# A change to a kernel

A Trainium2 kernel in raw Bass. Each change is traced through the code before it is run; then its result is given, and at the end why.

## The inputs

The reference program's inputs, by name, type and shape:

~~~text
L0_attn_a_x: float32 [4, 512, 256]
L0_attn_a_log_decay: float32 [16]
L0_attn_a_Wq: float32 [256, 256]
L0_attn_a_Wk: float32 [256, 256]
L0_attn_a_Wv: float32 [256, 256]
L0_attn_a_Wo: float32 [256, 256]
L0_attn_a_Wg1: float32 [256, 16]
L0_attn_a_Wg2: float32 [16, 256]
L0_attn_a_norm_w: float32 [256]
L0_attn_b_Wq: float32 [256, 256]
L0_attn_b_Wk: float32 [256, 64]
L0_attn_b_Wv: float32 [256, 64]
L0_attn_b_Wout: float32 [256, 256]
L0_ffn_gate_weight: float32 [32, 256]
L0_ffn_gate_up_proj: float32 [32, 192, 256]
L0_ffn_down_proj: float32 [32, 256, 96]
~~~

## The kernel

This version passes the check below. Parts that the changes do not touch are left out, as marked.

~~~python
from contextlib import ExitStack, contextmanager
import concourse.bass as bass
import numpy as np
from concourse import mybir
F32 = mybir.dt.float32
F32R = mybir.dt.float32r
I32 = mybir.dt.int32
U32 = mybir.dt.uint32
ALU = mybir.AluOpType
ACT = mybir.ActivationFunctionType
AX = mybir.AxisListType
P = 128
B, N, D = 4, 512, 256
TT = N // P
NT = B * TT
# ... lines 16 to 25 left out
ROW = D + 2 * E
ROOM = NT * P + P
# ... lines 28 to 31 left out
STORED = DUMMY + E * P
# ... lines 33 to 36 left out
TILES = NT * RANKS + E
COVERED[-1] = TILES
PHASES = ((1, 24), (2, 28), (3, TILES - 52))
WIDE = E * 2 * INTER
AREA = 4 * TT * H * HD + TT * QKV + 3 * 4 * TT * KV * HD
PASSES = (("hi", "hi"), ("hi", "lo"), ("lo", "hi"))
@contextmanager
def signals(nc):
    given = []
    def sem(name):
        given.append(nc.alloc_semaphore(name))
        return given[-1]
    yield sem
    nc.clear_and_free_semaphores(given)
    nc.all_engine_barrier()
class Area:
    def __init__(self, nc, ctx, name, columns):
        ctx.enter_context(nc.sbuf_tensor(name, [P, columns], F32))
        self.nc, self.name, self.end = nc, name, nc.sbuf_base
        self.start = self.end - 4 * columns
class Placer:
    def __init__(self, area, use, at=None):
        self.area, self.use, self.at = area, use, area.start if at is None else at
    def take(self, name, shape, dt):
        size = int(np.prod(shape[1:])) * 4
        v = self.area.nc.alloc_sbuf_tensor_at(f"{self.use}_{name}", shape, dt, offset=self.at)
        self.at += (size + 31) // 32 * 32
        assert self.at <= self.area.end
        return v
def loaded_parts(nc, ctx, name, shape):
    hi = ctx.enter_context(nc.sbuf_tensor(f"{name}_hi", shape, F32R))
    area = Area(nc, ctx, f"{name}_area", int(np.prod(shape[1:])))
    return Parts(hi, Placer(area, name).take("lo", shape, F32R)), Placer(area, name).take("raw", shape, F32)
class Steps:
    def __init__(self, eng, sem, base=0):
        self.eng, self.sem, self.base, self.n = eng, sem, base, 0
# ... lines 73 to 75 left out
    def settle(self):
        self.eng.wait_ge(self.sem, self.base + self.n)
class Parts:
    def __init__(self, hi, lo):
        self.hi, self.lo = hi, lo
    def __getitem__(self, i):
        return Parts(self.hi[i], self.lo[i])
def product(nc, out, stationary, moving, start, stop):
    pairs = [(s, m, sp, mp) for s, m in zip(stationary, moving) for sp, mp in PASSES]
    for i, (s, m, sp, mp) in enumerate(pairs):
        last = nc.tensor.matmul(out, s.hi if sp == "hi" else s.lo, m.hi if mp == "hi" else m.lo,
# ... lines 87 to 93 stand in the diff
    HT2 = TT // 2
    W = HT2 * P
    STEPS_AHEAD = UNITS // 2
    DRAIN = 11
    FINAL = 2 * QUADS + 2
    BY_ACT = 36
    SPREAD = ((0, 1), (2,), (4,), (5,), (6,), (3,), (7,), (8,), (9, 11), (10,), (12,), (13, 14), (15,), (16,))
    SPREAD_LAST = ((0, 1), (2,), (4,), (5,), (6,), (3,), (7,), (8,), (), (9, 11), (10,), (), (12,), (13,))
    PLACED = 11
# ... lines 103 to 109 stand in the diff
            return signal(f"a_{n}")
        def parts(n, shape):
            return Parts(sb(n + "_hi", shape, F32R), sb(n + "_lo", shape, F32R))
        def weight(n, shape):
            return loaded_parts(nc, ctx, f"a_{n}", shape)
        until_projected = Placer(area, "a_hi")
        w_qkv_hi = until_projected.take("w_qkv", [P, KD, 3 * D], F32R)
        split_at = until_projected.at
        w_qkv = Parts(w_qkv_hi, until_projected.take("w_qkv_lo", [P, KD, 3 * D], F32R))
        w_qkv_raw = Placer(area, "a_raw", split_at).take("w_qkv", [P, KD, 3 * D], F32)
# ... lines 120 to 159 left out
        norm = Norm(nc, sb, signal, "a_ln", xn, HT2)
# ... lines 161 to 177 left out
        y_ready, y_added = sem("y_ready"), sem("y_added")
        bank_front, banks_route, bank_y, bank_turned = 0, [ps[:, 1, :]] * 4, 2, 3
        bank_s, bank_o, bank_kv = 4, 6, 7
        ident_loaded = sem("ident_loaded")
        early = [(w_qkv, w_qkv_raw, d["Wqkv"]), (w_g1, w_g1_raw, d["Wg1"])]
        late = [(w_o, w_o_raw, d["Wo"])]
# ... lines 184 to 190 stand in the diff
            return not isinstance(chunk, int) or 0 <= chunk < NT
        def first(b):
            return isinstance(b, int) and b == 0
        def last(b):
            return isinstance(b, int) and b == B - 1
        def batches(body):
            for b in range(B):
                body(b)
        def steps_at(unit):
            for f in range(B - 1):
                at, table = unit - (f + 1) * UNITS - FINAL, SPREAD_LAST if f == B - 2 else SPREAD
                if 0 <= at < len(table):
                    for step in table[at]:
                        yield step, f
# ... lines 205 to 217 left out
        def scatters_at(unit):
            for k in range(sent_until(unit), sent_until(unit + 1)):
                yield k // routing.ALL, k % routing.ALL
            at = 2 * (unit - B * UNITS - 2 * QUADS)
            if 0 <= at < IN_DRAIN:
                yield B - 2, at
                yield B - 2, at + 1
# ... lines 225 to 233 left out
        def x_half(g, h, b):
            return X[:, bass.ds(b * TT + h * HT2, HT2), :]
        def split_loaded(eng, loads, loaded):
            eng.wait_ge(loaded, 16 * len(loads))
            for w, raw, _ in loads:
                nc.scalar.copy(w.hi[:, :, :], raw[:, :, :]).then_inc(w_hi_done, 1)
        def split_rest(eng, loads, before):
            for i, (w, raw, _) in enumerate(loads):
                eng.wait_ge(w_hi_done, before + i + 1)
                nc.vector.tensor_tensor(w.lo[:, :, :], raw[:, :, :], w.hi[:, :, :].bitcast(F32),
                                        ALU.subtract).then_inc(w_lo_done, 1)
        @block.sync
        def _(sp):
            first_loads(sp, 0)
            sp.dma_start(ident[:, :], d["ident"]).then_inc(ident_loaded, 16)
# ... lines 249 to 254 left out
            first_loads(sp, 1)
            sp.wait_ge(kv_sb, NT)
            load_down(sp)
        @block.tensor
        def _(pe):
            def project(s, g):
                x = [xt[:, k, :] for k in range(KD)]
                front, alone = front_of(s, g), isinstance(g, int) and g == 0
                if s == 1:
                    if some(g):
                        pe.wait_ge(kv_sb, HT2 * g)
                    for k in range(KD):
                        norm.turn(pe, g, k, ident, front[:, k * W:(k + 1) * W])
# ... lines 268 to 348 left out
            def finish(n, q, b):
# ... lines 350 to 356 left out
                if q == 1 and exists(c - 1):
# ... lines 358 to 360 left out
                    for j in range(QUADS):
                        ins = nc.tensor.transpose(ps[:, bank_turned, j * P:(j + 1) * P],
                                                  o_t[:, (n - 1) % 2, j * P:(j + 1) * P], ident[:, :])
                    ins.then_inc(o_turned, 1)
                if q == 3 and exists(c - 2):
                    pe.wait_ge(normed, c - 1)
                    if some(c - 2):
                        pe.wait_ge(y_added, c - 2)
                    for k in range(KD):
                        ins = nc.tensor.transpose(ps[:, bank_y, k * P:(k + 1) * P],
                                                  og_norm[:, k * P:(k + 1) * P], ident[:, :])
                    ins.then_inc(og_turned, 1)
            def body(b):
# ... lines 374 to 387 left out
            def route(unit):
                for step, f in steps_at(unit):
                    if (step, f) == (0, 0):
                        pe.wait_ge(tables_loaded, 16 * routing.TABLES)
# ... lines 392 to 397 left out
            batches(body)
# ... lines 399 to 402 left out
        @block.scalar
        def _(act):
# ... lines 405 to 462 left out
            def body(b):
# ... lines 464 to 489 left out
            batches(body)
# ... lines 491 to 493 left out
        @block.gpsimd
        def _(pool):
# ... lines 496 to 513 left out
            def body(b):
# ... lines 515 to 523 left out
            def route(unit):
                for f, k in scatters_at(unit):
                    routing.scatter(pool, f, k, xs_dram)
# ... lines 527 to 536 left out
            batches(body)
# ... lines 538 to 540 left out
        @block.vector
        def _(dve):
# ... lines 543 to 592 left out
            def finish(n, q, b):
# ... lines 594 to 598 left out
                if q == 2 and exists(c - 3):
                    dve.wait_ge(y_ready, c - 2)
                    x = X[:, bass.ds(c - 3, 1), :]
                    nc.vector.tensor_tensor(x, x, ps[:, bank_y, D:2 * D][:, None, :], ALU.add).then_inc(y_added, 1)
# ... lines 603 to 620 left out
                if q == 3 and exists(c - 1):
                    dve.wait_ge(sq_ready, c)
                    nc.vector.tensor_reduce(ss[:, :], sq[:, :].rearrange("p (h e) -> p h e", e=HD),
                                            AX.X, ALU.add).then_inc(ss_ready, 1)
# ... lines 625 to 628 left out
            def route(unit):
                for step, f in steps_at(unit):
                    if step == 0:
                        dve.wait_ge(y_added, TT * (f + 1))
                    if (step, f) == (0, 0):
                        dve.wait_ge(tables_loaded, 16 * routing.TABLES)
                    routing.vector(dve, step, f, banks_route)
            def body(b):
                for u in range(UNITS):
# ... lines 638 to 649 left out
                    if u % STEPS_AHEAD == STEPS_AHEAD - 1 and not last(b):
                        if first(b) and u < STEPS_AHEAD:
                            dve.wait_ge(x_loaded[1], 16)
# ... lines 653 to 657 left out
            dve.wait_ge(x_loaded[0], 16)
# ... lines 659 to 667 left out
            nc.vector.tensor_tensor(decay[:, :, :], decay[:, :, :], causal[:, None, :].broadcast_to([P, H, P]),
                                    ALU.mult).then_inc(decay_done, 1)
            dve.wait_ge(decay_done, 1)
            split_rest(dve, late, len(early))
            batches(body)
# ... lines 673 to 678 stand in the diff
            return take(f"{name}_{n}", shape, F32)
        def sem(n):
            return signal(f"{name}_{n}")
        self.nc, self.xn, self.tiles = nc, xn, tiles
        self.steps = 2 * tiles + 1
        self.stats = sb("stats", [P, tiles, 6])
        self.mean_var = sb("mean_var", [P, tiles, 2])
        self.eps = sb("eps", [P, tiles])
        self.var_eps = sb("var_eps", [P, tiles])
        self.root = sb("root", [P, tiles])
        self.rstd = sb("rstd", [P, tiles])
        self.root_ready = sem("root_ready")
        self.var_ready, self.rstd_ready = sem("var_ready"), sem("rstd_ready")
        self.xn_ready, self.turned = sem("xn_ready"), sem("turned")
        self.hi_ready, self.lo_ready = sem("hi_ready"), sem("lo_ready")
    def exponent(self, eng):
        self.nc.gpsimd.memset(self.root[:, :], -0.5).then_inc(self.root_ready, 1)
        eng.wait_ge(self.root_ready, 1)
    def statistics(self, eng, steps, f, x):
# ... lines 698 to 707 left out
    def invert(self, eng, f):
        eng.wait_ge(self.var_ready, f + 1)
        self.nc.gpsimd.tensor_tensor(self.rstd[:, :], self.var_eps[:, :], self.root[:, :],
                                     ALU.pow).then_inc(self.rstd_ready, 1)
    def scale(self, eng, f, x):
        if not (isinstance(f, int) and f == 0):
            eng.wait_ge(self.turned, KD * f)
        eng.wait_ge(self.rstd_ready, f + 1)
# ... lines 716 to 718 left out
    def turn(self, eng, f, k, ident, bank):
        eng.wait_ge(self.xn_ready, self.tiles * (f + 1))
        for t in range(self.tiles):
            ins = self.nc.tensor.transpose(bank[:, t * P:(t + 1) * P], self.xn[:, t, k * P:(k + 1) * P],
                                           ident[:, :])
        ins.then_inc(self.turned, 1)
    def high(self, eng, f, k, xt, bank):
        eng.wait_ge(self.turned, KD * f + k + 1)
        self.nc.scalar.copy(xt.hi[:, k, :], bank[:, 0:self.tiles * P]).then_inc(self.hi_ready, 1)
    def low(self, eng, f, k, xt, bank):
        eng.wait_ge(self.hi_ready, KD * f + k + 1)
        self.nc.vector.tensor_tensor(xt.lo[:, k, :], bank[:, 0:self.tiles * P], xt.hi[:, k, :].bitcast(F32),
                                     ALU.subtract).then_inc(self.lo_ready, 1)
    def wait_low(self, eng, f, k):
        eng.wait_ge(self.lo_ready, KD * f + k + 1)
class Tables:
    def __init__(self, nc, sb):
        self.upper = sb("upper", [P, P])
        self.ones = sb("ones", [P, P])
        self.w_r = sb("w_r", [P, KD, E])
        self.pad_rows = sb("pad_rows", [P, ROW])
        self.iota = sb("iota", [P, 2])
        self.shift = sb("shift", [P, 2])
        self.dummy = sb("dummy_row", [P, 2])
        self.first = sb("first", [P, E])
        self.expert = sb("expert", [P, CLASSES * E])
        self.first_row = sb("first_row", [P, E])
        self.carry = sb("carry", [P, E])
        self.slot = sb("slot", [P, TT])
class Routing:
# ... lines 749 to 754 left out
    def __init__(self, nc, take, signal, name, X, ident, tables, rows, xt, tab, pads, index):
        def sb(n, shape, dt=F32):
            return take(f"{name}_{n}", shape, dt)
        def sem(n):
            return signal(f"{name}_{n}")
        self.nc, self.X, self.ident, self.tables = nc, X, ident, tables
# ... lines 761 to 790 left out
        self.before = sb("before", [P, TT + 1, E])
        self.place = self.found
        self.placed8 = self.cum
        self.count = sb("count", [P, 2, E])
# ... lines 795 to 819 left out
        self.counted, self.listed, self.padded = sem("counted"), sem("listed"), sem("padded")
# ... lines 821 to 848 left out
    def tensor(self, pe, step, f, banks, apart=False):
        nc, ps = self.nc, banks
        if step in (4, 5):
            k = step - 4
            if k == 0:
                pe.wait_ge(self.xn_ready, TT * (f + 1))
                if f >= 1:
                    pe.wait_ge(self.counted, f)
            elif not apart:
                pe.wait_ge(self.xt_ready, KD * f + 1)
            for t in range(TT):
                ins = nc.tensor.transpose(ps[k][:, t * P:(t + 1) * P], self.x_rows(f)[:, t, k * P:(k + 1) * P],
                                          self.ident[:, :])
            ins.then_inc(self.turned, 1)
        if step == 6:
            pe.wait_ge(self.xt_ready, KD * (f + 1))
            for k in range(KD):
                for t in range(TT):
                    ins = nc.tensor.matmul(ps[2][t * E:(t + 1) * E, 0:P], self.tables.w_r[:, k, :],
                                           self.xt[:, k, t * P:(t + 1) * P], start=(k == 0), stop=(k == KD - 1),
                                           skip_group_check=True)
            ins.then_inc(self.rows_ready, 1)
        if step == self.TURN_LOGITS:
            pe.wait_ge(self.rows_sb, f + 1)
            nc.tensor.transpose(ps[2][:, P:2 * P], self.logit_rows[:, :], self.ident[:, :]).then_inc(self.logit_ready, 1)
        if step == 11:
            pe.wait_ge(self.chosen_ready, f + 1)
            out = ps[3][:, 0:TT * E]
            nc.tensor.matmul(out, self.tables.upper[:, :], self.chosen[:, :, :], start=True, stop=False)
            nc.tensor.matmul(out, self.tables.ones[:, :], self.before[:, 0:TT, :], start=False, stop=True)
            nc.tensor.matmul(ps[3][:, TT * E:(TT + 1) * E], self.tables.ones[:, :], self.before[:, TT, :],
                             start=True, stop=True)
            nc.tensor.matmul(ps[3][:, (TT + 1) * E:(TT + 2) * E], self.tables.ones[:, :], self.before[:, TT // 2, :],
                             start=True, stop=True).then_inc(self.pos_ready, 1)
    def scalar(self, act, step, f, banks):
        nc = self.nc
        if step in (4, 5):
# ... lines 886 to 894 left out
    def vector(self, dve, step, f, banks):
# ... lines 896 to 900 left out
        if step == 0:
            for t in range(TT):
                steps(nc.vector.bn_stats(self.stats[:, t, :], self.X[:, f * TT + t, :]))
# ... lines 904 to 909 left out
        if step == 2:
# ... lines 911 to 914 left out
            for t in range(TT):
                nc.vector.tensor_scalar(rows[:, t, 0:D], self.X[:, f * TT + t, :], self.mean_var[:, t, 0:1],
                                        self.rstd[:, t:t + 1], ALU.subtract, ALU.mult).then_inc(self.xn_ready, 1)
        if step == self.TURN_LOGITS:
            dve.wait_ge(self.logit_ready, f + 1)
            logit = banks[2][:, P:P + TT * E].rearrange("p (t e) -> p t e", e=E)
            steps(nc.vector.tensor_reduce(self.top[:, :], logit, AX.X, ALU.max))
# ... lines 922 to 924 left out
        if step == 7:
            dve.wait_ge(self.const_set, self.CONSTANTS)
            dve.wait_ge(self.exp_done, f + 1)
            steps(nc.vector.tensor_reduce(self.den[:, :], self.ex[:, :, :], AX.X, ALU.add))
# ... lines 929 to 936 left out
        if step == 8:
# ... lines 938 to 955 left out
            nc.vector.tensor_reduce(self.total[:, :], self.best[:, :, :], AX.X,
# ... lines 957 to 977 left out
        if step == 10:
# ... lines 979 to 984 left out
            steps(nc.vector.tensor_reduce(self.mass[:, :], self.kept[:, :, :], AX.X, ALU.add))
# ... lines 986 to 997 left out
        if step == 12:
# ... lines 999 to 1002 left out
            nc.vector.tensor_copy(self.count[:, :, :],
# ... lines 1004 to 1011 left out
            if f == B - 1:
                dve.wait_ge(self.counted, f + 1)
                nc.vector.tensor_scalar(self.pads[:, :], self.count[:, 0, :], -1.0, None, ALU.add).then_inc(self.padded, 1)
# ... lines 1015 to 1017 left out
        for n, (after, tiles) in enumerate(PHASES):
            if after == f and step in (14, 15, 16):
                self.list_tiles(dve, step, n, tiles)
    def tiles_of(self, steps, dst, count, more):
        nc = self.nc
        steps(nc.vector.tensor_scalar(self.counts[:, 0, :], count, float(more), None, ALU.add))
# ... lines 1024 to 1029 left out
    def count_tiles(self, dve, f):
# ... lines 1031 to 1034 left out
        steps(nc.vector.tensor_tensor(self.real[:, :, :], self.count[:, :, :],
# ... lines 1036 to 1044 left out
    def list_tiles(self, dve, step, n, tiles):
# ... lines 1046 to 1048 left out
        final = n == len(PHASES) - 1
# ... lines 1050 to 1091 left out
        if step == 16:
            steps(nc.vector.tensor_tensor(both(self.le), both(self.own),
                                          tables.expert[:, None, 0:Q * E].broadcast_to([P, 2, Q * E]), ALU.mult))
            steps(nc.vector.tensor_reduce(self.valid[:, :], both(self.own), AX.X, ALU.add))
            steps.settle()
            steps(nc.vector.tensor_reduce(self.eid[:, :], both(self.le), AX.X, ALU.add))
            steps(nc.vector.tensor_tensor(both(self.own), both(self.own), twice(self.ahead), ALU.mult))
            steps.settle()
            steps(nc.vector.tensor_reduce(self.row[:, :], both(self.own), AX.X, ALU.add))
# ... lines 1101 to 1103 left out
            if not final:
# ... lines 1105 to 1114 left out
            nc.vector.tensor_tensor(self.tab[:, n, 2:4], self.row[:, :], tables.dummy[:, :], ALU.add).then_inc(self.listed, 1)
        self.lst_n = steps.n
    def wait_tiles(self, eng, n):
        eng.wait_ge(self.listed, n + 1)
class Results:
    RING = 2
    FOLDS = RANKS.bit_length()
    def __init__(self, nc, sem, X, ys, slots, parts, y_dram):
        self.nc, self.X, self.ys, self.slots, self.parts, self.y_dram = nc, X, ys, slots, parts, y_dram
        self.scattered = [sem(f"scattered{i}") for i in range(RESULTS)]
        self.loaded = [sem(f"loaded{i}") for i in range(self.RING)]
        self.folded, self.added = sem("folded"), sem("added")
    def at(self, u):
        return (u - TILES // 2) % RESULTS
    def wait_free(self, eng, u):
        if u >= RESULTS:
            eng.wait_ge(self.scattered[self.at(u)], 32 * (u // RESULTS))
    def wait_scattered(self, eng, pairs):
        for u in range(max(0, pairs - RESULTS), pairs):
            eng.wait_ge(self.scattered[self.at(u)], 32 * (u // RESULTS + 1))
    def scatter(self, pool, u):
        i = self.at(u)
        for j in range(2):
            self.nc.gpsimd.indirect_dma_start(
                self.y_dram, bass.IndirectOffsetOnAxis(self.slots[:, i, j:j + 1].bitcast(U32), 0), self.ys[:, i, j, :],
                None, bounds_check=NT * P * RANKS - 1, oob_is_err=False).then_inc(self.scattered[i], 16)
# ... lines 1141 to 1145 left out
    def add(self, dve, t):
        dve.wait_ge(self.loaded[t % self.RING], 16 * (t // self.RING + 1))
        parts, left = self.parts[:, t % self.RING, :, :], RANKS
        for fold in range(self.FOLDS):
            pairs, left = left // 2, (left + 1) // 2
            self.nc.vector.tensor_tensor(parts[:, 0:pairs, :], parts[:, 0:pairs, :], parts[:, left:left + pairs, :],
                                         ALU.add).then_inc(self.folded, 1)
# ... lines 1153 to 1162 stand in the diff
    GU = 2 * INTER
    FLUSH = 4
    PADS_AT = 11
    PADS = 4
    PADS_EVERY = 2
# ... lines 1168 to 1174 stand in the diff
            return signal(f"{name}_{n}")
        xs = sb("xs", [P, RING, 2, ROW])
        xts = sb("xts", [P, 2, 2 * KD * P])
        gate = sb("gate", [P, 2, 2, INTER])
        h = sb("h", [P, 2, 2, P])
        hts = sb("hts", [P, 2, 2 * P])
        loaded = [sem(f"loaded{i}") for i in range(RING)]
        turned, xt_sb, gu_ready, silu_done = sem("turned"), sem("xt_sb"), sem("gu_ready"), sem("silu_done")
        h_zero, h_ready, h_turned, ht_sb = sem("h_zero"), sem("h_ready"), sem("h_turned"), sem("ht_sb")
# ... lines 1184 to 1196 stand in the diff
        def from_list(eng, engine, u, first, most):
            n, at = place(u)
            if at == 0:
                routing.wait_tiles(eng, n)
            return nc.values_load_multi_w_load_instructions(
                routing.tab[at:at + 1, n, first:first + 2], engines=[engine], min_val=0, max_val=most,
                skip_runtime_bounds_check_because="the list is clipped to the experts and their rows")[1]
        def experts_of(eng, engine, u):
            return from_list(eng, engine, u, 0, E - 1)
        def rows_of(sp, u):
            return from_list(sp, mybir.EngineType.SP, u, 2, STORED - P)
        @block.sync
        def _(sp):
            def load(u):
                n, at = place(u)
                if at == 0:
# ... lines 1213 to 1218 left out
                for j, row in enumerate(rows_of(sp, u)):
                    sp.dma_start(xs[:, u % RING, j, :], xs_dram[bass.ds(row, P), :]).then_inc(loaded[u % RING], 16)
            def store_pads(first, count):
                if first == 0:
                    sp.wait_ge(routing.padded, 1)
                rows = nc.values_load_multi_w_load_instructions(
                    routing.pads[0:1, first:first + count], engines=[mybir.EngineType.SP], min_val=0,
                    max_val=DUMMY - P, skip_runtime_bounds_check_because="an expert has at most every token")[1]
                for row in rows:
                    sp.dma_start(xs_dram[bass.ds(row, P), :],
                                 routing.tables.pad_rows[:, :]).then_inc(pads_stored, 16)
            def load_results(t):
# ... lines 1231 to 1233 left out
                if out_rows is not None and t >= results.RING:
                    store(t - results.RING)
            def store(t):
                sp.wait_ge(results.added, t + 1)
                sp.dma_start(out_rows[:, t, :], results.X[:, t, :]).then_inc(out_stored, 16)
# ... lines 1239 to 1248 left out
            if out_rows is not None:
                for t in range(NT - results.RING, NT):
                    store(t)
                sp.wait_ge(out_stored, 16 * NT)
        @block.tensor
        def _(pe):
            def turn(u):
# ... lines 1256 to 1258 left out
                for j in range(2):
                    for k in range(KD):
                        o = (KD * j + k) * P
                        ins = nc.tensor.transpose(ps[:, bank_x[u % 2], o:o + P], xs[:, u % RING, j, k * P:(k + 1) * P],
                                                  ident[:, :])
# ... lines 1264 to 1277 left out
            def turn_hidden(u):
# ... lines 1279 to 1281 left out
                for j in range(2):
                    ins = nc.tensor.transpose(ps[:, bank_h, j * P:(j + 1) * P], h[:, u % 2, j, :], ident[:, :])
# ... lines 1284 to 1288 left out
                for j in range(2):
                    ins = nc.tensor.matmul(ps[:, bank_y[u % 2], j * D:(j + 1) * D], hts[:, u % 2, j * P:(j + 1) * P],
                                           w_d[:, bass.ds(experts[j] * D, D)], start=True, stop=True)
                ins.then_inc(down_ready, 1)
            held = {}
# ... lines 1294 to 1301 stand in the diff
                if 0 <= u - 1 < PAIRS:
                    held[u - 1] = gate_up(u - 1)
                if 0 <= u - 2 < PAIRS:
# ... lines 1305 to 1314 stand in the diff
                act.wait_ge(turned, u + 1)
                if u >= 2:
                    act.wait_ge(gu_ready, u - 1)
                nc.scalar.copy(xts[:, u % 2, :], ps[:, bank_x[u % 2], :]).then_inc(xt_sb, 1)
            def silu(u):
# ... lines 1320 to 1329 left out
            def keep_result(u):
                act.wait_ge(down_ready, u + 1)
                results.wait_free(act, u)
                nc.scalar.copy(results.ys[:, results.at(u), :, :],
                               ps[:, bank_y[u % 2], :].rearrange("p (j n) -> p j n", j=2)).then_inc(y_ready, 1)
            wait_before(act)
            for step, f in steps_at(0):
                routing.scalar(act, step, f, bank_route)
            for u in range(PAIRS + FLUSH):
# ... lines 1339 to 1346 left out
                for step, f in steps_at(u) if u > 0 else ():
                    routing.scalar(act, step, f, bank_route)
        @block.vector
        def _(dve):
            def gated(u):
# ... lines 1352 to 1354 left out
                i = results.at(u)
# ... lines 1356 to 1370 left out
            for u in range(PAIRS + 6 * TT):
                if 0 <= u - 1 < PAIRS:
                    gated(u - 1)
                for step, f in steps_at(u):
                    routing.vector(dve, step, f, bank_route)
                for t in adds_at(u):
                    results.add(dve, t)
        @block.gpsimd
# ... lines 1379 to 1385 stand in the diff
                    routing.gpsimd(pool, step, f)
                for f, k in now:
                    routing.scatter(pool, f, k, xs_dram)
                for v in results_at(u):
                    pool.wait_ge(y_ready, v + 1)
                    results.scatter(pool, v)
            if out_rows is None:
                results.wait_scattered(pool, PAIRS - LATER)
def attention(nc, block, signal, X, ident, ps, d, area, turned_area, routing, xs_dram, results, load_down):
# ... lines 1395 to 1397 left out
    UNITS = KV * GROUP
# ... lines 1399 to 1405 left out
    with ExitStack() as ctx:
        def sb(n, shape, dt=F32):
            return ctx.enter_context(nc.sbuf_tensor(f"b_{n}", shape, dt))
        def sem(n):
            return signal(f"b_{n}")
        w_qkv, w_qkv_raw = loaded_parts(nc, ctx, "b_w_qkv", [P, KD * QKV])
        wqkv = Parts(*(w.rearrange("p (k n) -> p k n", k=KD) for w in (w_qkv.hi[:, :], w_qkv.lo[:, :])))
        w_out, w_out_raw = loaded_parts(nc, ctx, "b_w_out", [P, KD, D])
        cos = sb("cos", [P, TT, HD])
        sin = sb("sin", [P, TT, HD])
        ahead = Placer(area, "b")
# ... lines 1417 to 1427 left out
        norm = Norm(nc, sb, signal, "ln", xn)
# ... lines 1429 to 1452 left out
        y_ready, y_added = sem("y_ready"), sem("y_added")
# ... lines 1454 to 1458 left out
        ROUTE = {10: 0, 11: 1, 12: 2, 16: 4, 17: 5, 18: 6, 19: 3, 20: 7, 22: 8, 24: 9, 26: 10, 29: 11, 30: 12, 31: 13}
        ROUTE_LAST = {10: 0, 11: 1, 12: 2, 13: 4, 14: 5, 15: 6, 16: 3, 17: 7, 18: 8, 19: 9, 20: 10, 21: 11, 22: 12, 23: 13, 24: 14}
# ... lines 1461 to 1474 left out
        def x_of(f):
            return X[:, bass.ds(f * TT, TT), :]
# ... lines 1477 to 1482 left out
        def steps_at(slot, b):
            table = ROUTE_LAST if last(b) else ROUTE
            if b >= 1 and slot in table:
                for step in (table[slot], table[slot] + 1) if slot == UNITS - 1 else (table[slot],):
                    for part in routing.PARTS.get(step, (step,)):
                        yield part, b - 1
        def slots_of(spans, slot):
            at = 0
            for begin, end, each in spans:
                if begin <= slot < end:
                    return range(at + (slot - begin) * each, at + (slot - begin + 1) * each)
                at += (end - begin) * each
            return range(0)
        def scatters_at(slot, b):
            if b == B - 2:
                for k in slots_of(((2, 10, 1), (17, 27, 2)), slot):
                    yield 0, k
            if last(b):
                for k in slots_of(((0, 10, 1), (12, 21, 2)), slot):
                    yield 1, k
                for k in slots_of(((23, UNITS, 2),), slot):
                    yield 2, k
        def results_at(slot, b):
            if b < 0:
                for i in slots_of(((0, 7, 1), (17, 19, 2)), slot):
                    yield LATE_PAIRS[i]
        def adds_at(slot, b):
            sums = {-1: {9: 4, 16: 5, 26: 6, 30: 7}, 0: {1: 8, 3: 9, 13: 10, 28: 11}, 1: {13: 12, 23: 13, 27: 14, 31: 15}}
            if b in sums and slot in sums[b]:
                yield sums[b][slot]
        def batches(body):
            for b in range(B):
                body(b, b < B - 1)
        @block.sync
        def _(sp):
# ... lines 1518 to 1520 left out
            for t in range(TT, NT):
# ... lines 1522 to 1527 left out
            load_down(sp)
        @block.tensor
        def _(pe):
            def prepare(slot, f):
                if slot == 6:
# ... lines 1533 to 1535 left out
                    for k in range(KD):
                        norm.turn(pe, f, k, ident, ps[:, 4 + k, :])
# ... lines 1538 to 1548 left out
            def turn(f, i):
# ... lines 1550 to 1561 left out
                for t in range(TT):
                    rows = q_stack[:, t * H + 2 * i:t * H + 2 * i + 2, :].rearrange("p r c -> p (r c)")
                    ins = nc.tensor.transpose(ps[:, turn_bank(f, i), t * P:(t + 1) * P], rows, ident[:, :])
                ins.then_inc(q_turned, 1)
                if i % 2 == 0:
                    for t in range(TT):
                        ins = nc.tensor.transpose(ps[:, turn_bank(f, i) + 1, t * P:(t + 1) * P],
                                                  k_stack[:, t * KV + i // 2, :], ident[:, :])
# ... lines 1570 to 1597 left out
            def turn_values(g, b):
# ... lines 1599 to 1603 left out
                elif not first(b):
                    pe.wait_ge(y_added, 2 * b)
                for t in range(TT):
                    ins = nc.tensor.transpose(ps[:, bank_out, t * P:(t + 1) * P], enc[:, t * P:(t + 1) * P],
                                              ident[:, :])
                ins.then_inc(enc_turned, 1)
            def turn_heads(y, b):
# ... lines 1611 to 1614 left out
                elif y == 1:
                    pe.wait_ge(y_added, 2 * b + 1)
                for k in range(KD):
                    for t in range(2):
                        ins = nc.tensor.transpose(heads_bank(y, b)[:, (2 * k + t) * P:(2 * k + t + 1) * P],
                                                  heads[:, 2 * y + t, k * P:(k + 1) * P], ident[:, :])
# ... lines 1621 to 1641 left out
            def body(b, more):
# ... lines 1643 to 1666 left out
            batches(body)
# ... lines 1668 to 1670 left out
        @block.scalar
        def _(act):
# ... lines 1673 to 1704 left out
            def body(b, more):
# ... lines 1706 to 1728 left out
            batches(body)
            for slot in range(FINISH):
                finish(slot, B - 1)
        @block.gpsimd
        def _(pool):
# ... lines 1734 to 1740 left out
            def body(b, more):
                for u in range(UNITS):
# ... lines 1743 to 1748 left out
                    for f, k in scatters_at(u, b):
                        routing.scatter(pool, f, k, xs_dram)
# ... lines 1751 to 1762 left out
            batches(body)
        @block.vector
        def _(dve):
            half = HD // 2
            def rotate(t, f, steps):
                def table(v, o, n):
# ... lines 1769 to 1776 left out
                steps(nc.vector.tensor_tensor(cos_term, rows, table(cos, 0, HD), ALU.mult))
                steps(nc.vector.tensor_tensor(sin_term[:, :, 0:half], rows[:, :, half:HD], table(sin, 0, half),
                                              ALU.mult))
                steps(nc.vector.tensor_tensor(sin_term[:, :, half:HD], rows[:, :, 0:half], table(sin, half, half),
                                              ALU.mult))
                steps.settle()
            def prepare(slot, f, done):
# ... lines 1784 to 1795 left out
                if 11 <= slot < 11 + TT:
                    t = slot - 11
                    dve.wait_ge(squares_done, TT * f + t + 1)
                    steps(nc.vector.tensor_reduce(ssq[:, 0, t:t + 1], squares[:, t, 0:D], AX.X, ALU.add))
                    steps(nc.vector.tensor_reduce(ssq[:, 1, t:t + 1], squares[:, t, D:ROT], AX.X, ALU.add))
# ... lines 1801 to 1859 left out
            def add_out(y, b):
                dve.wait_ge(y_ready, 2 * b + y + 1)
                x = X[:, bass.ds(b * TT + 2 * y, 2), :]
                nc.vector.tensor_tensor(x, x, project_bank(y, b).rearrange("p (t n) -> p t n", t=2),
                                        ALU.add).then_inc(y_added, 1)
# ... lines 1865 to 1879 left out
            def body(b, more):
                done = 0
                for u in range(UNITS):
# ... lines 1883 to 1894 left out
                    for step, f in steps_at(u, b):
                        if step == 0:
                            dve.wait_ge(y_added, 2 * (f + 1))
                        routing.vector(dve, step, f, banks_route)
                    for t in adds_at(u, b):
# ... lines 1900 to 1902 left out
            for slot in range(UNITS):
                for t in adds_at(slot, -1):
# ... lines 1905 to 1915 left out
            batches(body)
            for slot in range(FINISH):
                finish(slot, B - 1)
        return y_added, 2 * B
def program(nc, d, out):
    x_rows = d["x"].rearrange("b (t p) n -> p (b t) n", p=P)
    out_rows = out.rearrange("b (t p) n -> p (b t) n", p=P)
    with ExitStack() as ctx:
        signal = ctx.enter_context(signals(nc))
        def sb(n, shape, dt=F32):
            return ctx.enter_context(nc.sbuf_tensor(n, shape, dt))
        X = sb("X", [P, NT, D])
        ident = sb("ident", [P, P])
        ps = ctx.enter_context(nc.psum_tensor("ps", [P, 8, N], F32))
        w_gu = sb("w_gu", [P, KD, WIDE])
        area = Area(nc, ctx, "area", AREA)
        w_d = {use: Placer(area, use).take("w_d", [P, E * D], F32) for use in ("f", "g")}
        tables = Tables(nc, sb)
        rows = sb("route_rows", [P, Routing.RINGS, TT, ROW])
        turned_area = Area(nc, ctx, "turned_area", KD * N)
# ... lines 1936 to 1939 left out
        xs_dram = nc.dram_tensor("expert_rows", (STORED, ROW), F32, kind="Internal").ap()
        y_dram = nc.dram_tensor("result_rows", (NT * P * RANKS, D), F32, kind="Internal").ap()
# ... lines 1942 to 1944 left out
        x_loaded = [signal(f"x_loaded{i}") for i in range(2)]
        tables_loaded, pad_loaded = signal("tables_loaded"), signal("pad_loaded")
        gu_loaded, dummy_stored = signal("gu_loaded"), signal("dummy_stored")
        down_loaded = {use: signal(f"down_loaded_{use}") for use in ("f", "g")}
# ... lines 1949 to 1954 left out
        def load_down(sp, use):
            sp.dma_start(w_d[use][:, :], d["Wdown"]).then_inc(down_loaded[use], 16)
        def first_loads(sp, part):
            if part == 0:
                sp.dma_start(X[:, 0:TT, :], x_rows[:, 0:TT, :]).then_inc(x_loaded[0], 16)
                return
            sp.dma_start(X[:, TT:NT, :], x_rows[:, TT:NT, :]).then_inc(x_loaded[1], 16)
            for dst, src in loads:
                sp.dma_start(dst, src).then_inc(tables_loaded, 16)
            sp.dma_start(tables.pad_rows[:, :], d["pad_rows"]).then_inc(pad_loaded, 16)
            sp.dma_start(w_gu[:, :, :], d["Wgu"].rearrange("p (k n) -> p k n", k=KD)).then_inc(gu_loaded, 16)
# ... lines 1966 to 1985 stand in the diff
                yield B - 2, scattered + 2 * u
                yield B - 2, scattered + 2 * u + 1
            at = 2 * (u - max(left, placed[use]))
            if left <= u and 0 <= at < Routing.ALL:
                yield B - 1, at
                yield B - 1, at + 1
        def early_pairs(scattered, use):
            return 2 if (Routing.ALL - scattered) // 2 <= placed[use] + 1 else 0
        def results_at(u, scattered, last):
            use = "g" if last else "f"
            left = max((Routing.ALL - scattered) // 2, placed[use])
            pairs = TILES // 2 if last else TILES // 2 - LATER
            early = early_pairs(scattered, use)
            if u == left - 1:
                for v in range(early):
                    yield v
            if u == left + Routing.ALL // 2:
                for v in range(early, pairs):
                    yield v
        def sums_at(u, last):
            first, every, count = (59, 3, NT) if last else (66, 2, TT)
            at = u - first
            if at >= 0 and at % every != every - 1:
                t = at // every * (every - 1) + at % every
                if t < count:
                    yield t
        def loads_at(u, last):
            return sums_at(u - 3, last)
        def weights_ready(use):
            def wait(eng):
                eng.wait_ge(gu_loaded, 16)
                eng.wait_ge(down_loaded[use], 16)
                eng.wait_ge(dummy_stored, 16)
            return wait
        for use in ("f", "g"):
            with signals(nc) as of_routing, ExitStack() as held:
                def take(n, shape, dt=F32):
                    return held.enter_context(nc.sbuf_tensor(n, shape, dt))
# ... lines 2024 to 2041 stand in the diff
                        lambda u: loads_at(u, final), lambda u: sums_at(u, final), out_rows if final else None,
                        weights_ready(use), shared)
                held_results = results
def halves(w):
    return np.ascontiguousarray(w.reshape(KD, P, -1).transpose(1, 0, 2).reshape(P, -1))
# ... lines 2047 to 2050 left out
def constants():
    f = np.float32
    c = {"ident": np.eye(P, dtype=f)}
# ... lines 2054 to 2109 left out
~~~

## The check

Each version is built for the chip and then run in the instruction-level simulator with its race detector on. The run must end, and the outputs must be finite and agree with the reference within bounds. A version can fail by a data race, a semaphore race, a deadlock, NaN or inf, wrong values, a read of memory that it has not written, or a refusal by the build. The simulator fills memory that was never written with NaN and refuses most reads of bytes that still belong to an earlier tile.

## Change 1, to the kernel above

~~~diff
--- before.py
+++ after.py
@@ -87,7 +87,7 @@
                                 start=start and i == 0, stop=stop and i == len(pairs) - 1,
                                 skip_group_check=True)
     return last
-def lightning(nc, X, ident, ps, d, area, routing, xs_dram, tables_loaded, first_loads, x_loaded, load_down):
+def lightning(nc, block, signal, X, ident, ps, d, area, routing, xs_dram, tables_loaded, first_loads, x_loaded, load_down):
     HH = H // KD
     QUADS = H // 4
     UNITS = QUADS * TT
@@ -103,7 +103,6 @@
     WITH_POWER = 3
     IN_DRAIN = 4
     with ExitStack() as ctx:
-        signal = ctx.enter_context(signals(nc))
         def sb(n, shape, dt=F32):
             return ctx.enter_context(nc.sbuf_tensor(f"a_{n}", shape, dt))
         def sem(n):
@@ -184,7 +183,6 @@
         consts = [(w_g2, d["Wg2"]), (norm_w, d["norm_w"]), (ld_heads, d["ld_heads"]), (ld_rows, d["ld_rows"]),
                   (gap, d["gap"]), (causal, d["causal"]), (ahead, d["ahead"]), (left, d["left"]),
                   (head_rows, d["head_rows"]), (diagonal, d["diagonal"])]
-        block = ctx.enter_context(nc.Block())
         def some(count):
             return not isinstance(count, int) or count > 0
         def exists(chunk):
@@ -673,6 +671,7 @@
             for u in range(UNITS, UNITS + DRAIN):
                 finish(u // QUADS, u % QUADS, B - 1)
                 route(UNITS * (B - 1) + u)
+        return y_added, NT
 class Norm:
     def __init__(self, nc, take, signal, name, xn, tiles=TT):
         def sb(n, shape):
@@ -1153,10 +1152,10 @@
             dve.wait_ge(self.folded, self.FOLDS * t + fold + 1)
         self.nc.vector.tensor_tensor(self.X[:, t, :], self.X[:, t, :], parts[:, 0, :], ALU.add).then_inc(self.added, 1)
 class Shared:
-    def __init__(self, block, signal, finished, count):
-        self.body, self.sem, self.finished, self.count = block, signal, finished, count
+    def __init__(self, block, signal, finished, count, routed_first):
+        self.body, self.sem, self.finished, self.count, self.routed_first = block, signal, finished, count, routed_first
 def experts(nc, ident, ps, name, routing, w_gu, w_d, xs_dram, results, steps_at, scatters_at, results_at, loads_at,
-            adds_at, out_rows, wait_weights, shared=None):
+            adds_at, out_rows, wait_weights, shared):
     RING = 8
     PAIRS = TILES // 2
     LAST = len(PHASES) - 1
@@ -1168,7 +1167,7 @@
     assert PADS_AT + PADS_EVERY * (E // PADS - 1) < (TILES - PHASES[-1][1]) // 2
     LOADED = [COVERED[sum(t >= n for n in (2 * TT, 3 * TT, 3 * TT + TT // 2))] // 2 for t in range(NT)]
     with ExitStack() as ctx:
-        signal = shared.sem if shared else ctx.enter_context(signals(nc))
+        signal = shared.sem
         def sb(n, shape, dt=F32):
             return ctx.enter_context(nc.sbuf_tensor(f"{name}_{n}", shape, dt))
         def sem(n):
@@ -1184,13 +1183,13 @@
         down_ready, y_ready, pads_stored = sem("down_ready"), sem("y_ready"), sem("pads_stored")
         out_stored = sem("out_stored")
         bank_x, bank_gu, bank_h, bank_y = (0, 2), (3, 4), 5, (6, 7)
-        bank_route = [ps[:, 1, :], ps[:, 7, :], ps[:, 1, :], ps[:, 1, :]]
+        first_routed = shared.routed_first
+        bank_route = [ps[:, 1, :], ps[:, 7 if first_routed else 1, :], ps[:, 1, :], ps[:, 1, :]]
         starts = [sum(tiles for _, tiles in PHASES[:n]) // 2 for n in range(len(PHASES))]
         assert nc.sbuf_base <= RESULTS_AT
-        block = shared.body if shared else ctx.enter_context(nc.Block())
+        block = shared.body
         def wait_before(eng):
-            if shared:
-                eng.wait_ge(shared.finished, shared.count)
+            eng.wait_ge(shared.finished, shared.count)
         def place(u):
             n = max(n for n, start in enumerate(starts) if start <= u)
             return n, u - starts[n]
@@ -1294,8 +1293,8 @@
             wait_before(pe)
             wait_weights(pe)
             for step, f in steps_at(0):
-                if not (shared and step == 11):
-                    routing.tensor(pe, step, f, bank_route, apart=True)
+                if not (shared.routed_first and step == 11):
+                    routing.tensor(pe, step, f, bank_route, apart=first_routed)
             for u in range(PAIRS + FLUSH):
                 if u < PAIRS:
                     turn(u)
@@ -1305,10 +1304,10 @@
                     turn_hidden(u - 2)
                 if 0 <= u - 3 < PAIRS:
                     down(u - 3, held.pop(u - 3))
-                if shared and u == 1:
+                if shared.routed_first and u == 1:
                     routing.tensor(pe, 11, B - 1, bank_route, apart=True)
                 for step, f in steps_at(u) if u > 0 else ():
-                    routing.tensor(pe, step, f, bank_route, apart=True)
+                    routing.tensor(pe, step, f, bank_route, apart=first_routed)
         @block.scalar
         def _(act):
             def keep_x(u):
@@ -1379,7 +1378,7 @@
         def _(pool):
             for u in range(PAIRS + FLUSH):
                 now = list(scatters_at(u))
-                if shared and u == 0:
+                if shared.routed_first and u == 0:
                     f, k = now.pop(0)
                     routing.scatter(pool, f, k, xs_dram)
                 for step, f in steps_at(u):
@@ -1966,20 +1965,18 @@
             sp.wait_ge(pad_loaded, 16)
             sp.dma_start(xs_dram[DUMMY:STORED, :].rearrange("(b p) n -> p b n", p=P),
                          tables.pad_rows[:, None, :].broadcast_to([P, E, ROW])).then_inc(dummy_stored, 16)
-        together = {"f": ((0, 1, 2, 4, 5, 6, 3, 7), (8,), (9, 11), (10, 12), (13,), (14,), (15,), (16,)),
+        together = {"f": ((0, 1), (2, 4), (5,), (6,), (3, 7), (), (8,), (9, 11), (10,), (12,), (13,), (14,), (15,), (16,)),
                     "g": ((0, 1, 2, 4, 5, 6, 3, 7, 8, 9, 11, 10, 12), (), (13,), (), (14,), (), (15,), (), (16,))}
         placed = {use: 1 + max(u for u, steps in enumerate(together[use]) if 12 in steps) for use in together}
-        listed = ((14,), (15,), (16,))
+        listed = ((), (), (14,), (15,), (), (16,))
         def steps_at(u, held):
-            use = "f" if held else "g"
-            if held and placed[use] <= u < placed[use] + len(listed):
-                for step in listed[u - placed[use]]:
+            table = together["f" if held else "g"]
+            if u < len(table):
+                for step in table[u]:
+                    yield step, B - 1
+            if held and u < len(listed):
+                for step in listed[u]:
                     yield step, B - 2
-                return
-            at = u - len(listed) if held and u >= placed[use] else u
-            if at < len(together[use]):
-                for step in together[use][at]:
-                    yield step, B - 1
         def scatters_at(u, scattered, use):
             left = (Routing.ALL - scattered) // 2
             if u < left:
@@ -2024,18 +2021,17 @@
                 routing = Routing(nc, take, of_routing, f"{use}_route", X, ident, tables, rows, route_xt, tab, pads,
                                   index)
                 results = Results(nc, lambda n: signal(f"{use}_result_{n}"), X, ys, slots, parts, y_dram)
-                shared = None
+                block = held.enter_context(nc.Block())
                 if use == "f":
-                    lightning(nc, X, ident, ps, d, area, routing, xs_dram, tables_loaded, first_loads, x_loaded,
-                              lambda sp: load_down(sp, "f"))
+                    finished, count = lightning(nc, block, of_routing, X, ident, ps, d, area, routing, xs_dram,
+                                                tables_loaded, first_loads, x_loaded, lambda sp: load_down(sp, "f"))
                     scattered = 4
                 else:
-                    block = held.enter_context(nc.Block())
                     finished, count = attention(nc, block, of_routing, X, ident, ps, d, area, turned_area, routing, xs_dram,
                                                 held_results, lambda sp: load_down(sp, "g"))
-                    shared = Shared(block, of_routing, finished, count)
                     scattered = 18
                 final = use == "g"
+                shared = Shared(block, of_routing, finished, count, final)
                 experts(nc, ident, ps, use, routing, w_gu, w_d[use], xs_dram, results,
                         lambda u: steps_at(u, not final),
                         lambda u: scatters_at(u, scattered, use), lambda u: results_at(u, scattered, final),
~~~

### Trace

1. The hunks, in order.
- `lightning` takes `block` and `signal` as arguments. Its own `signals(nc)` context and `nc.Block()` go away, so the `a_*` semaphores now come from `of_routing`.
- It returns `y_added, NT`.
- `Shared` gains `routed_first`. `experts` always has a `shared`, always takes its block and semaphores, and `wait_before` always waits.
- `bank_route[1]` is bank 1 for "f" and stays bank 7 for "g". `apart` is False for "f".
- The step 11 and first-scatter special cases now test `routed_first`.
- `together["f"]` spreads over 14 units, and `listed` runs at units 2, 3 and 5 beside it.
- `program` enters the block for both uses and builds `Shared` for both.

2. Names and lifetimes. `return y_added, NT` stands at eight columns, inside `with ExitStack() as ctx`, so lightning's SBUF is released there while the block is still open. The semaphores live in `of_routing`. `held` is the later context of the same `with`, so the block closes before `clear_and_free_semaphores`. Names carry the prefixes `a_`, `f_` and `f_route_`, so none collide. The sum of live semaphores cannot be formed from the printed lines. The Trainium skill's overview gives 256 per core.

3. Does the count NT match? `UNITS = QUADS * TT`. `finish` uses q up to 3, and `DRAIN = 11` with `FINAL = 2*QUADS+2` fits QUADS = 4, so UNITS = 16. `y_added` rises when q == 2 and c-3 exists. The last chunk, 15, needs c = 18 = 12 + 6, so u = 4*6 + 2 = 26 = UNITS + DRAIN - 1, the last trip of the drain. Increments come at c = 3..18, which is 16 = NT. The wait can be met and is met only by the last one.

4. With the barrier gone, can the experts overwrite lightning's bytes early? `xs`, `xts`, `gate`, `h` and `hts` may lie where `a_*` tensors lay.
- PE runs `wait_before(pe)` before any turn, and ACT runs `wait_before(act)` before any copy.
- The final `y_added` follows `dve.wait_ge(y_ready, c - 2)`, which follows the last projection on PE. That projection follows the og and normalisation chain on ACT and DVE.
- SP's start stands in omitted lines (1239 to 1248), and so does DVE's (1356 to 1370). "g" already shares its block with `attention`, and its list 0 is ready long before `attention` ends. The same loader therefore needed a hold there, through the same `wait_before`. That is support, not proof.
- Pool's printed experts body writes none of these tensors: it does routing steps, scatters of `rows`, and results.

No printed access is left unordered.

5. PSUM across the join. Lightning uses banks 0 to 7, and the experts use 0, 2, 3, 4, 5, 6, 7 plus bank 1 for routing. PE writes banks 0 and 2 only after `y_added` reaches 16, and the add that raises it is the last printed reader of bank 2. Routing in lightning ends for f = 2 at entry 12 of `SPREAD_LAST`, u = 22, before that add. Bank 1 is next written by step 4 of f = 3, after `pe.wait_ge(self.counted, f)` with f = 3.

6. Bank 1 for both transposes. Step 4 fills `ps[0]` and step 5 fills `ps[1]`, now the same bank. Could step 5 overwrite step 4's data before ACT copies it? With `apart` False the branch `elif not apart: pe.wait_ge(self.xt_ready, KD * f + 1)` runs, so the first copy is done. Step 6 waits for `KD * (f + 1)` before it writes columns 0 to 127. Step 11 waits for `chosen_ready`, downstream of the logits. This is lightning's own arrangement, `[ps[:, 1, :]] * 4` with the default `apart`. For "g", `first_routed` is True and nothing changes.

7. The spread table.
- Units for f = 3: 0:(0,1), 1:(2,4), 2:(5), 3:(6), 4:(3,7), 6:(8), 7:(9,11), 8:(10), 9:(12), 10:(13), 11 to 13: 14, 15, 16. So `placed["f"]` goes from 4 to 10.
- The scatter spans 8+20 and 10+18 in `attention` give ALL = 28, so `left` = (28-4)/2 = 12.
- `max(12, 10)` is still 12, so f = 3 scatters begin at u = 12, after step 12 at u = 9.
- `early_pairs`: 12 <= 11 is false, as 12 <= 5 was. Results still begin at 12 + 14 = 26.

The margin in `early_pairs` is one unit, but it holds.

8. Deadlock. Pairs 0-11 use list 0, 12-25 list 1, and 26 onward list 2.
- Step 16 of f = 2 is at u = 5, where DVE has needed only `gated(4)`. Step 16 of f = 3 is at u = 13, after `gated(12)`, and pair 12 needs list 1 and the f = 2 scatters of Pool units 0..11. Those units can wait only on DVE trips up to 11, so on pairs below 12.
- At u = 7, PE step 11 waits for `chosen_ready` from step 8, in DVE trip 6, which first needs `gated(5)`. PE issued `gate_up(5)` in the trip before. PE's `turn_hidden(5)` needs `gated(5)` from DVE trip 6.
- At u = 4, step 3 on PE waits for logit rows from step 6, at u = 3.
- `store_pads` at 11 waits for `padded`, set in step 12 at DVE trip 9, which needs pair 8 only.

No cycle appears.

9. Interleaved listing. Formerly f = 2 was listed between steps 12 and 13 of f = 3. Now 14, 15 and 16 fall at u = 2, 3, 5, between f = 3's steps 5 and 8. Does `count` change under the list? Step 12 of f = 3 rewrites it at u = 9 and step 13 follows at u = 10, both after step 16 at u = 5. Step 13 of f = 2 ran in lightning at u = 22. `self.lst_n = steps.n` carries the list's count between its parts. Whether `le`, `own` or `ahead` share bytes with the tensors live from step 3 to step 8 is in omitted lines. The printed aliases are `place = found` and `placed8 = cum`, and neither names a list tensor.

10. Step 0 in the experts reads X of f = 3, while lightning's own route adds `dve.wait_ge(y_added, TT * (f + 1))`. The printed experts loop has no such wait, and the Trainium skill warns that the drain does not make a same-engine read-after-write safe on VectorE. The wait, if any, lies in the omitted start of DVE's body (1356 to 1370). "g" needs the same one for `attention`'s adds, so the printed lines show no fault specific to this change.

11. Weighing. The riskiest access is the experts' first write over released lightning memory and PSUM. The line that closes it is `eng.wait_ge(shared.finished, shared.count)` with `y_added` at 16. Remaining doubt lies in a late lightning reader outside the y chain, a race, and in list scratch sharing, wrong values. Neither is shown by a printed line. The forecast is a pass.

Verdict before the run: it passes the check (chance of passing: 73 in 100).

### Result

The version passed the check. It also gave the right result on a Trainium2 chip.

## Why change 1 passed

A near version failed with a data race:

~~~text
PsumBankConflict: PSUM bank conflict (core 0): Activation READ(ps) and the earlier PE WRITE(ps) both use PSUM bank 7, partitions 0-31, and nothing orders them: the earlier instruction is PE instruction #1085 and engine Activation is only synchronized with PE instructions through #1073.
Prior Instruction I-5172 :  PE Matmult out=[dt.float32@ps_set+3840:[[4096, 128], [1, 256]]] in=[dt.float32@f_w_d_49_set:R[PE_tmp_5170][[8192, 128], [1, 256]], dt.float32@f_hts_set+384:[[512, 128], [1, 128]]] start_tensor_calc=True stop_tensor_calc=True tile_size=(128, 128) tile_position=(0, 0)  update:S[f_down_ready]++1
[cut]
~~~

From that version to this one (the hunks that bear on the fault; 9 others are left out):

~~~diff
--- before.py
+++ after.py
@@ -1185,11 +1184,11 @@
         out_stored = sem("out_stored")
         bank_x, bank_gu, bank_h, bank_y = (0, 2), (3, 4), 5, (6, 7)
-        bank_route = [ps[:, 1, :], ps[:, 7, :], ps[:, 1, :], ps[:, 1, :]]
+        first_routed = shared.routed_first
+        bank_route = [ps[:, 1, :], ps[:, 7 if first_routed else 1, :], ps[:, 1, :], ps[:, 1, :]]
         starts = [sum(tiles for _, tiles in PHASES[:n]) // 2 for n in range(len(PHASES))]
         assert nc.sbuf_base <= RESULTS_AT
-        block = shared.body if shared else ctx.enter_context(nc.Block(no_gpsimd_drain=True))
+        block = shared.body
         def wait_before(eng):
-            if shared:
-                eng.wait_ge(shared.finished, shared.count)
+            eng.wait_ge(shared.finished, shared.count)
         def place(u):
             n = max(n for n, start in enumerate(starts) if start <= u)
@@ -1306,8 +1305,8 @@
                 if 0 <= u - 3 < PAIRS:
                     down(u - 3, held.pop(u - 3))
-                if shared and u == 1:
+                if shared.routed_first and u == 1:
                     routing.tensor(pe, 11, B - 1, bank_route, apart=True)
                 for step, f in steps_at(u) if u > 0 else ():
-                    routing.tensor(pe, step, f, bank_route, apart=True)
+                    routing.tensor(pe, step, f, bank_route, apart=first_routed)
         @block.scalar
         def _(act):
@@ -1967,18 +1966,16 @@
             sp.dma_start(xs_dram[DUMMY:STORED, :].rearrange("(b p) n -> p b n", p=P),
                          tables.pad_rows[:, None, :].broadcast_to([P, E, ROW])).then_inc(dummy_stored, 16)
-        spread = {2: (0, 1), 3: (2, 4, 5), 4: (6,), 5: (3,), 6: (7,), 7: (8,), 8: (9, 11), 9: (10,), 10: (12,),
-                  11: (13,), 12: (14,), 13: (15,), 14: (16,)}
-        together = {"f": tuple(spread.get(u, ()) for u in range(15)),
+        together = {"f": ((0, 1), (2, 4), (5,), (6,), (3, 7), (), (8,), (9, 11), (10,), (12,), (13,), (14,), (15,), (16,)),
                     "g": ((0, 1, 2, 4, 5, 6, 3, 7, 8, 9, 11, 10, 12), (), (13,), (), (14,), (), (15,), (), (16,))}
         placed = {use: 1 + max(u for u, steps in enumerate(together[use]) if 12 in steps) for use in together}
-        listed = ((14, 15), (16,))
+        listed = ((), (), (14,), (15,), (), (16,))
         def steps_at(u, held):
-            if held and u < len(listed):
-                for step in listed[u]:
-                    yield step, B - 2
             table = together["f" if held else "g"]
             if u < len(table):
                 for step in table[u]:
                     yield step, B - 1
+            if held and u < len(listed):
+                for step in listed[u]:
+                    yield step, B - 2
         def scatters_at(u, scattered, use):
             left = (Routing.ALL - scattered) // 2
~~~

The place most likely to break is a PSUM bank shared by routing and the pair pipeline.

In the near version `bank_route` gave slot 1 to `ps[:, 7, :]`, and `spread` put steps 4 and 5 at unit 3 and step 6 at unit 4. In unit 4 PE issues `down(1)` first, into `bank_y[1]`, which is bank 7. Only afterwards does step 6 reach `pe.wait_ge(self.xt_ready, KD * (f + 1))`. The message fits: `ps_set+3840` is 7*512+256, the j = 1 half, and `f_hts_set+384` is the odd slot. The Activation read is likely the step 5 copy, since it is not named.

Here "f" routes through bank 1 alone, which the pairs never write. Inside bank 1, `apart=first_routed` is False, so `pe.wait_ge(self.xt_ready, KD * f + 1)` holds step 5 until step 4's copy is done. The new table would also put step 6's wait, at unit 3, ahead of `down(1)` at unit 4; bank 7 with this table was not run. "g" keeps bank 7, but issues step 5 in unit 0, and step 6's wait with it, before any `down`.

The rule is in the message and the Trainium skill's PSUM page: two engines on one bank and quadrant must be ordered.

The trace in hindsight. The forecast was right. Steps 5 and 9 each hold a false number: entry 12 of `SPREAD_LAST`, at u = 22, is step 12, and step 13 of f = 2, the last of lightning's routing steps, is entry 13, at u = 23. That is still before the last add at u = 26, so their conclusions stand. Step 6 decided it for bank 1: the `elif not apart` wait and step 6's `KD * (f + 1)` wait close the reuse. It did not ask how `down` on odd pairs would meet a routing copy in bank 7 once the steps are spread, so that risk was closed without being named. Step 11 ranked the join first instead. Steps 4, 9 and 10 rested on left-out lines: SP's and DVE's starts, the list scratch, and the wait before step 0. The pass settles those doubts for the simulator, and the right result on the chip agrees for that run.

To carry over. When routing steps are spread into a running pipeline, list for each PSUM bank they borrow which pipeline write comes next on PE, and check that PE waits for the borrower's copy before that write.
